# A change to a kernel

A Trainium2 kernel in raw Bass. Each change is traced through the code before it is run; then its result is given, and at the end why.

## The inputs

From the reference program:

~~~python
kernel_name = 'mk_recurrent_d2_jaxref_r8_3ecdf3'
~~~

The reference program's inputs, by name, type and shape:

~~~text
L0_attn_hidden_states: float32 [4, 512, 256]
L0_attn_in_proj_w: float32 [256, 8512]
L0_attn_conv_w: float32 [4352, 4]
L0_attn_conv_b: float32 [4352]
L0_attn_dt_bias: float32 [64]
L0_attn_A_log: float32 [64]
L0_attn_D_param: float32 [64]
L0_attn_norm_w: float32 [4096]
L0_attn_out_proj_w: float32 [4096, 256]
L0_ffn_w_gate_up: float32 [2048, 256]
L0_ffn_w_down: float32 [256, 1024]
L1_attn_Wqkv: float32 [256, 768]
L1_attn_bqkv: float32 [768]
L1_attn_Wo: float32 [256, 256]
L1_attn_bo: float32 [256]
L1_ffn_gate: float32 [256, 32]
L1_ffn_gate_up_proj: float32 [32, 256, 192]
L1_ffn_down_proj: float32 [32, 96, 256]
~~~

## The kernel

This version passes the check below. Parts that the changes do not touch are left out, as marked.

~~~python
import concourse.bass as bass
from concourse import mybir
from contextlib import ExitStack, contextmanager
F32 = mybir.dt.float32
F32R = mybir.dt.float32r
ALU = mybir.AluOpType
ACT = mybir.ActivationFunctionType
AX = mybir.AxisListType
P = 128
BATCH, SEQ, DM = 4, 512, 256
T = BATCH * SEQ
NT = T // P
KT = DM // P
CPB = SEQ // P
HEADS, HD, NS = 64, 64, 128
DI = HEADS * HD
PAIRS = HEADS // 2
DUOS = PAIRS // 2
UNITS = 2 * BATCH
EPS = 1e-5
EXPERTS, TOPK, FW = 32, 4, 96
# ... lines 22 to 28 left out
def phase_semaphores(nc, tag):
    taken = []
    def sem(name):
        taken.append(nc.alloc_semaphore(f"{tag}_{name}"))
        return taken[-1]
    yield sem
    nc.clear_and_free_semaphores(taken)
    nc.all_engine_barrier()
def split_matmuls(pe, out, w_hi, w_lo, x_hi, x_lo, seeded=False, more=False):
    n = len(w_hi)
    part = seeded or more
    for k in range(n):
        pe.matmul(out, w_hi[k], x_hi[k], start=(k == 0 and not seeded), stop=False, skip_group_check=part)
# ... lines 42 to 141 stand in the diff
                q, s = divmod(j - lag, UNITS)
# ... lines 143 to 148 stand in the diff
        slots(k)
    slots(DUOS - 1)
    slots(DUOS)
def even(stage):
    def even_units(k, j):
        if j % 2 == 0:
            stage(k, j)
    return even_units
def odd(stage):
    def odd_units(k, j):
# ... lines 159 to 165 stand in the diff
    STEPS, LAG, R = BATCH * MT, 2, 3
    CH, TILES, RAW, W = 512, 4, 4, 3 * P
    HT = T // 2
    with ExitStack() as ctx:
        sb = lambda n, s, d=F32: ctx.enter_context(nc.sbuf_tensor(f"ffn_{n}", s, d))
        sem = ctx.enter_context(phase_semaphores(nc, "ffn"))
        x = sb("x", [P, NT, DM])
        stats, mv = sb("stats", [P, NT, 6]), sb("mv", [P, NT, 2])
        veps, std, rstd, shift = (sb(n, [P, NT]) for n in ("veps", "std", "rstd", "shift"))
# ... lines 175 to 183 left out
        y, b_t = sb("y", [P, 2, SEQ]), sb("b_t", [P, SEQ])
# ... lines 185 to 187 left out
        last, last_b = sb("last", [P, NT // 2]), dt_t[:, :].rearrange("p (h c) -> p h c", h=HEADS)
# ... lines 189 to 192 left out
        side = [ctx.enter_context(nc.psum_tensor(f"ffn_side{i}", [P, SEQ], F32)) for i in range(2)]
# ... lines 194 to 202 left out
        x_in, raw_in = [sem(f"x_in{b}") for b in range(BATCH)], [sem(f"raw_in{i}") for i in range(RAW)]
        block = ctx.enter_context(nc.Block())
# ... lines 205 to 274 left out
        def _(pool):
            pool.memset(ident[:, :], 0.0).then_inc(const, 1)
            pool.memset(causal[:, :], 1.0).then_inc(const, 1)
            pool.wait_ge(const, 2)
            pool.affine_select(out=ident[:, :], in_=ident[:, :], compare_op=ALU.not_equal, fill=1.0, base=0,
                               pattern=[[-1, P]], channel_multiplier=1).then_inc(const, 1)
            pool.affine_select(out=causal[:, :], in_=causal[:, :], compare_op=ALU.is_ge, fill=0.0, base=0,
                               pattern=[[1, P]], channel_multiplier=-1).then_inc(const, 1)
            pool.memset(blank[:, :], 0.0).then_inc(blank_set, 1)
            pool.memset(keep[:, :], 1.0).then_inc(keep_done, 1)
            pool.wait_ge(keep_done, 1)
            pool.memset(chunks(keep[:, :])[:, :, 0:1], 0.0).then_inc(keep_done, 1)
        @block.tensor
        def _(pe):
            def turn(g):
                pe.wait_ge(xn_even, g + 1)
                pe.wait_ge(xn_odd, g + 1)
                wait(pe, lo_done, g - 1)
                for k in range(KT):
                    for t in range(2):
                        last = pe.transpose(side[g % 2][:, (2 * k + t) * P:(2 * k + t + 1) * P],
                                            x[:, 2 * g + t, k * P:(k + 1) * P], ident[:, :])
                last.then_inc(turned, 1)
# ... lines 298 to 341 left out
            def turn_b(b):
                pe.wait_ge(bc_ready, 2 * b + 2)
                pe.wait_ge(taps, 3 * (2 * b + 2))
                for c in range(CPB):
# ... lines 346 to 353 stand in the diff
                pe.wait_ge(ready, 1)
                for q in range(2):
# ... lines 356 to 379 left out
        def _(act):
# ... lines 381 to 383 left out
            def deviation(i, ts):
                act.wait_ge(veps_done, i + 1)
                act.activation(std[:, ts], veps[:, ts], ACT.Sqrt).then_inc(std_done, 1)
            def odd_tile(g):
                t = 2 * g + 1
                act.wait_ge(shift_done, 1 if g < 2 else 2)
                act.activation(x[:, t, :], x[:, t, :], ACT.Identity, bias=shift[:, t:t + 1], scale=rstd[:, t:t + 1])\
                   .then_inc(xn_odd, 1)
            def high(g):
                act.wait_ge(turned, g + 1)
                act.activation(xt_hi[:, :, g * 2 * P:(g + 1) * 2 * P], side[g % 2][:, :].rearrange("p (k t) -> p k t", k=KT),
                               ACT.Copy).then_inc(hi_done, 1)
# ... lines 396 to 409 left out
            def take_dt(b):
                rows = halves[b // 2][0]
                act.wait_ge(proj_dt, b + 1)
                if b == 0:
                    act.wait_ge(prm_in, 48)
                act.activation(v[rows, b % 2 * SEQ:(b % 2 + 1) * SEQ], side[b % 2][rows, :], ACT.Identity, bias=dp[rows, 0:1])\
                   .then_inc(v_ready, 1)
            def conv_first(b, s):
                act.wait_ge(proj, 2 * b + s + 1)
                wait(act, bc_ready, 2 * (b - 1) + s + 1 if b else 0)
                act.activation(y[:, s, :], side[s][:, :], ACT.Identity, bias=cp[:, s, 4:5], scale=cp[:, s, 3:4])\
                   .then_inc(conv0, 1)
            def conv_silu(b, s):
# ... lines 423 to 429 stand in the diff
                act.wait_ge(xn_even, NT // 2)
                act.wait_ge(turned, NT // 2)
                act.activation(av, v[:, :], ACT.Abs).then_inc(scal["abs"], 1)
                act.wait_ge(scal["abs"], 1)
                act.activation(av, av, ACT.Exp, scale=-1.0).then_inc(scal["exp"], 1)
# ... lines 435 to 497 left out
        def _(dve):
# ... lines 499 to 502 left out
            def statistics(i, b, e):
                ts = slice(b * CPB, e * CPB)
                for t in range(b * CPB, e * CPB):
                    if t % CPB == 0:
                        dve.wait_ge(x_in[t // CPB], 16)
                    dve.bn_stats(stats[:, t, :], x[:, t, :]).then_inc(stats_done, 1)
                dve.wait_ge(stats_done, CPB * (b + e))
                for t in range(b * CPB, e * CPB):
                    dve.bn_aggr(mv[:, t, :], stats[:, t, :]).then_inc(stats_done, 1)
                dve.wait_ge(stats_done, 2 * CPB * e)
                dve.tensor_scalar(veps[:, ts], mv[:, ts, 1], EPS, None, ALU.add).then_inc(veps_done, 1)
# ... lines 514 to 524 left out
            def low(g):
                dve.wait_ge(hi_done, g + 1)
                cols = slice(g * 2 * P, (g + 1) * 2 * P)
                dve.tensor_tensor(xt_lo[:, :, cols], side[g % 2][:, :].rearrange("p (k t) -> p k t", k=KT),
                                  xt_hi[:, :, cols].bitcast(F32), ALU.subtract).then_inc(lo_done, 1)
# ... lines 530 to 538 left out
            def conv_taps(b, s):
                dve.wait_ge(conv0, 2 * b + s + 1)
                for j in range(1, 4):
                    wait(dve, taps, 3 * (2 * b + s) + j - 1 if j > 1 else 0)
                    dve.scalar_tensor_tensor(y[:, s, j:SEQ], side[s][:, 0:SEQ - j], cp[:, s, 3 - j:4 - j], y[:, s, j:SEQ],
# ... lines 544 to 555 stand in the diff
                    dve.wait_ge(tr, 2 * f + q + 1)
                    for i in range(2):
                        src = side[q][:, :].rearrange("p (c i k e) -> p c i k e", c=CPB, i=2, e=2)[:, :, i, :, :]
# ... lines 559 to 620 left out
            for n in range(STEPS):
# ... lines 622 to 642 left out
                if n - 3 in CONV_AT:
                    take_b(CONV_AT[n - 3])
# ... lines 645 to 651 stand in the diff
        sem = ctx.enter_context(phase_semaphores(nc, "ssm"))
        pb = lambda n, s=(SEQ,): ctx.enter_context(nc.psum_tensor(f"ssm_{n}", [P, *s], F32))
        R = 4
        L = UNITS
# ... lines 656 to 658 left out
        prm = sb("prm", [P, L, 6])
# ... lines 660 to 666 stand in the diff
        xs = sb("xs", [P, R, SEQ])
        sg = sb("sg", [P, L, SEQ])
        xdt = sb("xdt", [P, R, SEQ])
        xw = sb("xw", [P, 2, SEQ - P])
        S = sb("S", [P, 2, CPB - 1, P])
        t1 = sb("t1", [P, 2, SEQ - P])
        t2 = sb("t2", [P, R, SEQ])
# ... lines 674 to 679 stand in the diff
                 "tr_done xdt_ready xw_ready d_ready exp_done m_ready yd_done st_done s1_done rec_done yo_done "
                 "t2_done t1_done hs_done h_ready sq_done acc_done out_done oacc_done "
                 "flags_done own_set zeroed relu_done wo_hi_done h_hi_done h_lo_done")
        (w_in, wo_in, w_hi_done, w_ready, wo_ready, x_ready, g_ready, conv0_done, taps_done, gate_done, xs_ready,
         tr_done, xdt_ready, xw_ready, d_ready, exp_done, m_ready, yd_done, st_done, s1_done, rec_done, yo_done,
         t2_done, t1_done, hs_done, h_ready, sq_done, acc_done, out_done, oacc_done,
# ... lines 686 to 697 stand in the diff
        @block.sync
        def _(sp):
            def weights(k, j):
                if j == 0 and not first(k):
                    wait(sp, w_ready, 2 * k - 2)
                    sp.dma_start(w_raw.rearrange("p e k n -> p e (k n)"),
                                 w_dram[bass.ds(2 * k, 2)].rearrange("e p n -> p e n")).then_inc(w_in, 16)
# ... lines 705 to 717 left out
            def cum_rows(k, j):
# ... lines 719 to 724 left out
                sp.dma_start(other[0:2, r, :, :].bitcast(F32), heads.rearrange("e s t -> s e t")).then_inc(other_in[r], 16)
                sp.dma_start(own[2:2 + 2 * CPB, r, :, :].bitcast(F32), heads.rearrange("e s (c t) -> (s c) e t", t=P))\
                  .then_inc(own_in[r], 16)
            def exp_cum(k, j):
                r, b, pair = j % R, j // 2, 2 * k + j % 2
                wait(sp, t1_done, N(k, j) - R)
                for i in range(2):
                    sp.dma_start(er[i * HD:(i + 1) * HD, r, :],
# ... lines 733 to 739 stand in the diff
                c = slice(s * P, (s + 1) * P)
                cols = slice(j // 2 * SEQ, (j // 2 + 1) * SEQ)
# ... lines 742 to 744 left out
                split_matmuls(pe, bank[:, :], [w_hi[:, j % 2, i, c] for i in range(KT)],
                              [w_lo[:, j % 2, i, c] for i in range(KT)], [xt_hi[:, i, cols] for i in range(KT)],
                              [xt_lo[:, i, cols] for i in range(KT)]).then_inc(done, 1)
# ... lines 748 to 766 left out
            def y_diag(k, j):
# ... lines 768 to 780 left out
            def states(k, j):
                n = N(k, j)
                pe.wait_ge(xw_ready, n)
# ... lines 784 to 798 stand in the diff
                n, e = N(k, j), j % 2
# ... lines 800 to 802 left out
                if e == 0:
                    wait(pe, oacc_done, BATCH * k + j // 2)
                for c in range(CPB):
                    cs = slice(c * P, (c + 1) * P)
# ... lines 807 to 814 stand in the diff
                if j < 2 and not first(k):
                    act.wait_ge(w_in, 16 * k)
                    act.wait_ge(g_ready, UNITS * k - 1 + j)
                    act.activation(w_hi[:, j, :, :], w_raw[:, j, :, :], ACT.Copy).then_inc(w_hi_done, 1)
# ... lines 819 to 825 stand in the diff
            def gate(k, j):
# ... lines 827 to 829 left out
                act.activation(sg[:, j, :], pg[:, :], ACT.Silu).then_inc(gate_done, 1)
            def conv_silu(k, j):
                n = N(k, j)
                act.wait_ge(taps_done, 3 * n)
                wait(act, t2_done, n - R)
                act.activation(xs[:, j % R, :], y[:, j % 2, :], ACT.Silu).then_inc(xs_ready, 1)
            def clamp(k, j):
                act.wait_ge(d_ready, N(k, j))
                act.activation(pd[:, :, :], pd[:, :, :], ACT.Relu).then_inc(relu_done, 1)
            def decay(k, j):
                act.wait_ge(relu_done, N(k, j))
                act.activation(pd[:, :, :], pd[:, :, :], ACT.Exp, scale=-1.0).then_inc(exp_done, 1)
            def first_state(k, j):
# ... lines 843 to 853 left out
            def h_high(k, j):
# ... lines 855 to 857 left out
                act.activation(h_hi[:, j % 2, :], h[:, j % R, :], ACT.Copy).then_inc(h_hi_done, 1)
            def squares(k, j):
                n = N(k, j)
# ... lines 861 to 868 stand in the diff
                if j < 2 and not first(k):
                    dve.wait_ge(w_hi_done, 2 * k + j - 1)
                    dve.tensor_tensor(w_lo[:, j, :, :], w_raw[:, j, :, :], w_hi[:, j, :, :].bitcast(F32), ALU.subtract)\
# ... lines 872 to 879 left out
            def conv_taps(k, j):
                n = N(k, j)
                dve.wait_ge(conv0_done, n)
                for i in range(1, 4):
                    if i > 1:
                        dve.wait_ge(taps_done, 3 * (n - 1) + i - 1)
                    dve.scalar_tensor_tensor(y[:, j % 2, i:SEQ], px[:, 0:SEQ - i], prm[:, j, 3 - i:4 - i],
                                             y[:, j % 2, i:SEQ], ALU.mult, ALU.add).then_inc(taps_done, 1)
# ... lines 888 to 894 stand in the diff
                                  pty[:, :].rearrange("p (n d) -> p n d", d=HD),
# ... lines 896 to 906 stand in the diff
                dve.wait_ge(yd_done, n)
# ... lines 908 to 923 left out
            def off_term(k, j):
                n = N(k, j)
                dve.wait_ge(yo_done, n)
                dve.wait_ge(er_in[j % R], 32 * (2 * k + j // R + 1))
                wait(dve, hs_done, n - 2)
                dve.tensor_tensor(t1[:, j % 2, :], ps[:, 0:SEQ - P], er[:, j % R, :], ALU.mult).then_inc(t1_done, 1)
            def add_out(k, j):
                if first(k) and j == 1:
                    dve.wait_ge(zeroed, 1)
                dve.wait_ge(out_done, N(k, j))
# ... lines 934 to 944 stand in the diff
                n = N(k, j)
# ... lines 946 to 967 left out
            def add_squares(k, j):
# ... lines 969 to 1042 stand in the diff
def attention_constants_phase(nc, ident_b, block_b, head_mask, later, ones, count, floor):
    with ExitStack() as ctx:
        sem = ctx.enter_context(phase_semaphores(nc, "ac"))
        s1, s2 = sem("ready"), sem("count")
        ci = ctx.enter_context(nc.sbuf_tensor("ac_ci", [P, CPB], mybir.dt.int32))
        block = ctx.enter_context(nc.Block())
        @block.gpsimd
        def _(pool):
# ... lines 1051 to 1069 left out
        def _(dve):
            dve.wait_ge(s2, 1)
            dve.tensor_copy(count[:, :], ci[:, :]).then_inc(s2, 1)
def attention_phase(nc, xt_hi, xt_lo, w_dram, b_dram, bv_dram, wo_dram, bo_dram, ident, s1_dram, meta, slot_i, xn_d, sorted_d):
    with ExitStack() as ctx:
        sb = lambda n, s, d=F32: ctx.enter_context(nc.sbuf_tensor(f"at_{n}", s, d))
        sem = ctx.enter_context(phase_semaphores(nc, "at"))
# ... lines 1077 to 1079 left out
        later, ones = sb("later", [P, P]), sb("ones", [P, P])
# ... lines 1081 to 1084 left out
        UNITS = HN * CPB
        w_raw = sb("w_raw", [P, KT, W])
        w_hi, w_lo = sb("w_hi", [P, KT, W], F32R), sb("w_lo", [P, KT, W], F32R)
        bias = sb("bias", [P, 2 * KT])
# ... lines 1089 to 1091 left out
        split = sb("split", [P, 4 * KT, SEQ], F32R)
# ... lines 1093 to 1112 left out
        pv = ctx.enter_context(nc.psum_tensor("at_pv", [P, SEQ], F32))
# ... lines 1114 to 1123 left out
        block = ctx.enter_context(nc.Block())
# ... lines 1125 to 1334 left out
            def high(b, m):
                act.wait_ge(full_done, b * 2 * KT + m + 1)
                act.activation((q_hi if m < KT else k_hi)[:, m % KT, :], full[:, m, :], ACT.Copy).then_inc(qk_hi_done, 1)
# ... lines 1338 to 1403 left out
            def low(b, m):
                dve.wait_ge(qk_hi_done, b * 2 * KT + m + 1)
                hi, lo = (q_hi, q_lo) if m < KT else (k_hi, k_lo)
                dve.tensor_tensor(lo[:, m % KT, :], full[:, m, :], hi[:, m % KT, :].bitcast(F32), ALU.subtract)\
                   .then_inc(qk_lo_done, 1)
# ... lines 1409 to 1488 left out
        sb = lambda n, s, d=F32: ctx.enter_context(nc.sbuf_tensor(f"ro_{n}", s, d))
        sem = ctx.enter_context(phase_semaphores(nc, "ro"))
# ... lines 1491 to 1500 left out
        tri, ones = sb("tri", [P, P], BF16), sb("ones", [P, P], BF16)
        one32, padded, ends = sb("one32", [P, EXPERTS]), sb("padded", [P, EXPERTS]), sb("ends", [P, EXPERTS])
# ... lines 1503 to 1512 left out
        w_in, w_hi_done, w_lo_done, product, taken, logits, step, exp_done, keep_done, sel_done, counted, const, stored = map(
            sem, "w_in w_hi_done w_lo_done product taken logits step exp_done keep_done sel_done counted const stored".split())
        block = ctx.enter_context(nc.Block())
        @block.sync
        def _(sp):
            sp.dma_start(wr[:, :, :], wg_dram.rearrange("(k p) n -> p k n", p=P)).then_inc(w_in, 16)
            sp.wait_ge(stored, 2)
            for z in range(2):
                sp.dma_start(expert_d[z], block_i[:, z:z + 1]).then_inc(stored, 16)
            sp.wait_ge(stored, 34)
# ... lines 1523 to 1563 left out
        def _(act):
            act.wait_ge(w_in, 16)
            act.activation(w_hi[:, :, :], wr[:, :, :], ACT.Copy).then_inc(w_hi_done, 1)
            for q in range(4):
                act.wait_ge(product, q + 1)
                act.activation(wt[:, q * SEQ:(q + 1) * SEQ], pw[q][0:EXPERTS, :], ACT.Copy).then_inc(taken, 1)
            act.wait_ge(step, 2)
            act.activation(l[:, :, :], l[:, :, :], ACT.Exp).then_inc(exp_done, 1)
# ... lines 1572 to 1634 left out
def experts_phase(nc, wg_dram, wu_dram, wd_dram, expert_d, rows_d, ident, y_d, x_dram, s_dram, out):
    with ExitStack() as ctx:
        sb = lambda n, s, d=F32: ctx.enter_context(nc.sbuf_tensor(f"moe_{n}", s, d))
        sem = ctx.enter_context(phase_semaphores(nc, "moe"))
# ... lines 1639 to 1641 left out
        RX, RY, EG = 3, 6, 4
        FG, RP = 2, 4
# ... lines 1644 to 1658 left out
        two = lambda n, s: [ctx.enter_context(nc.psum_tensor(f"moe_{n}{i}", s, F32)) for i in range(2)]
        px, ph, pt, py = two("px", [P, KT * P]), two("ph", [P, 2 * FW]), two("pt", [P, P]), two("py", [P, DM])
# ... lines 1661 to 1665 left out
        sent, planes_in = [sem(f"sent{i}") for i in range(RY)], [sem(f"planes_in{i}") for i in range(RP)]
        xs_in, out_sent = [sem(f"xs_in{i}") for i in range(FGROUPS)], [sem(f"out_sent{i}") for i in range(2)]
        block = ctx.enter_context(nc.Block())
# ... lines 1669 to 1820 left out
        def _(pool):
            pool.iota(sid_i[:, :], pattern=[[P, GROUPS * B]], base=1, channel_multiplier=1).then_inc(sid_done, 1)
            pool.wait_ge(sid_done, 1)
            pool.tensor_copy(sid[:, :], sid_i[:, :]).then_inc(sid_done, 1)
            for n in range(BLOCKS):
                g, i = divmod(n, B)
                pool.wait_ge(y_done, n + 1)
                pool.wait_ge(oid_done, g + 1)
                pool.indirect_dma_start(y_d, bass.IndirectOffsetOnAxis(oid[:, g % RX, i:i + 1], axis=0), y[:, n % RY, :], None,
                                        bounds_check=TOPK * T - 1, oob_is_err=False).then_inc(sent[n % RY], 16)
            for q in range(FGROUPS):
                pool.wait_ge(planes_in[q % RP], 64 * (q // RP + 1))
                pool.tensor_tensor(pl[:, q % RP, 2, :], pl[:, q % RP, 2, :], pl[:, q % RP, 3, :], ALU.add).then_inc(far_done, 1)
def recurrent_layers(nc, x, w_xg, w_bcdt, conv_bc, dt_prm, prm, w_out, f0_gate, f0_up, f0_down,
                     w_qkv, b_qk, b_v, w_o, b_o, w_router, f1_gate, f1_up, f1_down, out):
    dram = lambda n, s: nc.dram_tensor(n, s, F32).ap()
    scratch = (dram("cum_rows", [HEADS, BATCH, 2, SEQ]), dram("ecum", [HEADS, T]), dram("last", [HEADS, NT]),
               dram("tables", [P, PAIRS * BATCH * 3 * CPB * 2]))
    gate0, s1, x1, xn1 = (dram(n, [T, DM]) for n in ("gate0", "s1", "x1", "xn1"))
    sorted_d, planes = dram("sorted", [BLOCKS * P, ROW]), dram("planes", [TOPK * T, DM])
    expert_d = nc.dram_tensor("experts", [2, P, 1], mybir.dt.int32).ap()
    with ExitStack() as ctx:
        sb = lambda c, n, s, d=F32: c.enter_context(nc.sbuf_tensor(n, s, d))
        ident, causal = sb(ctx, "ident", [P, P]), sb(ctx, "causal", [P, P])
        feat = ctx.enter_context(ExitStack())
        xt_hi, xt_lo = sb(feat, "xt_hi", [P, KT, T], F32R), sb(feat, "xt_lo", [P, KT, T], F32R)
        with ExitStack() as mamba:
# ... lines 1848 to 1861 stand in the diff
        feat.close()
        experts_phase(nc, f1_gate, f1_up, f1_down, expert_d, sorted_d, ident, planes, x1, s1, out)
# ... lines 1864 to 1901 left out
~~~

## The check

Each version is built for the chip and then run in the instruction-level simulator with its race detector on. The run must end, and the outputs must be finite and agree with the reference within bounds. A version can fail by a data race, a semaphore race, a deadlock, NaN or inf, wrong values, a read of memory that it has not written, or a refusal by the build. The simulator fills memory that was never written with NaN and refuses most reads of bytes that still belong to an earlier tile.

## Change 1, to the kernel above

~~~diff
--- before.py
+++ after.py
@@ -42,100 +42,10 @@
         pe.matmul(out, w_hi[k], x_lo[k], start=False, stop=False, skip_group_check=part)
         last = pe.matmul(out, w_lo[k], x_hi[k], start=False, stop=(k == n - 1 and not more), skip_group_check=part)
     return last
-def layernorm_phase(nc, tag, x_dram, ident, xt_hi, xt_lo, x=None, xn_dram=None):
-    G = 4
-    PAIRT = NT // 2
-    with ExitStack() as ctx:
-        sb = lambda n, s, d=F32: ctx.enter_context(nc.sbuf_tensor(f"{tag}_{n}", s, d))
-        sem = ctx.enter_context(phase_semaphores(nc, tag))
-        loads = x is None
-        if loads:
-            x = sb("x", [P, NT, DM])
-        xn = sb("xn", [P, NT, DM])
-        stats = sb("stats", [P, NT, 6])
-        mv = sb("mv", [P, NT, 2])
-        veps = sb("veps", [P, NT])
-        std = sb("std", [P, NT])
-        rstd = sb("rstd", [P, NT])
-        shift = sb("shift", [P, NT])
-        pt = ctx.enter_context(nc.psum_tensor(f"{tag}_pt", [P, 4, KT, 2 * P], F32))
-        x_in = [sem(f"x_in{g}") for g in range(NT // G)]
-        stats_done, veps_done, std_done = sem("stats_done"), sem("veps_done"), sem("std_done")
-        xn_odd_done = sem("xn_odd_done")
-        xn_done, transposed, hi_done, lo_done = sem("xn_done"), sem("transposed"), sem("hi_done"), sem("lo_done")
-        xn_out = sem("xn_out")
-        block = ctx.enter_context(nc.Block())
-        xv = x_dram.rearrange("(t p) d -> p t d", p=P) if loads else None
-        @block.sync
-        def _(sp):
-            for g in range(NT // G if loads else 0):
-                sp.dma_start(x[:, g * G:(g + 1) * G, :], xv[:, g * G:(g + 1) * G, :]).then_inc(x_in[g], 16)
-            if xn_dram is not None:
-                for g in range(NT // G):
-                    sp.wait_ge(xn_done, (g + 1) * G // 2)
-                    sp.wait_ge(xn_odd_done, (g + 1) * G // 2)
-                    sp.dma_start(xn_dram.rearrange("(t p) d -> p t d", p=P)[:, g * G:(g + 1) * G, :],
-                                 xn[:, g * G:(g + 1) * G, :]).then_inc(xn_out, 16)
-                sp.wait_ge(xn_out, 16 * NT // G)
-        @block.vector
-        def _(dve):
-            for t in range(NT):
-                if loads and t % G == 0:
-                    dve.wait_ge(x_in[t // G], 16)
-                dve.bn_stats(stats[:, t, :], x[:, t, :]).then_inc(stats_done, 1)
-            dve.wait_ge(stats_done, NT)
-            for t in range(NT):
-                dve.bn_aggr(mv[:, t, :], stats[:, t, :]).then_inc(stats_done, 1)
-            dve.wait_ge(stats_done, 2 * NT)
-            dve.tensor_scalar(veps[:, :], mv[:, :, 1], EPS, None, ALU.add).then_inc(veps_done, 1)
-            dve.wait_ge(std_done, 1)
-            dve.reciprocal(rstd[:, :], std[:, :]).then_inc(veps_done, 1)
-            dve.wait_ge(veps_done, 2)
-            dve.scalar_tensor_tensor(shift[:, :], mv[:, :, 0], -1.0, rstd[:, :], ALU.mult, ALU.mult).then_inc(veps_done, 1)
-            def low_part(g):
-                dve.wait_ge(hi_done, g + 1)
-                dve.tensor_tensor(xt_lo[:, :, g * 2 * P:(g + 1) * 2 * P], pt[:, g % 4, :, :],
-                                  xt_hi[:, :, g * 2 * P:(g + 1) * 2 * P].bitcast(F32),
-                                  ALU.subtract).then_inc(lo_done, 1)
-            for g in range(PAIRT):
-                dve.tensor_scalar(xn[:, 2 * g, :], x[:, 2 * g, :], mv[:, 2 * g, 0:1], rstd[:, 2 * g:2 * g + 1],
-                                  ALU.subtract, ALU.mult).then_inc(xn_done, 1)
-                if g:
-                    low_part(g - 1)
-            low_part(PAIRT - 1)
-        @block.tensor
-        def _(pe):
-            for g in range(PAIRT):
-                pe.wait_ge(xn_done, g + 1)
-                pe.wait_ge(xn_odd_done, g + 1)
-                if g >= 4:
-                    pe.wait_ge(lo_done, g - 3)
-                for k in range(KT):
-                    for t in range(2):
-                        last = pe.transpose(pt[:, g % 4, k, t * P:(t + 1) * P],
-                                            xn[:, 2 * g + t, k * P:(k + 1) * P], ident[:, :])
-                last.then_inc(transposed, 1)
-        @block.scalar
-        def _(act):
-            act.wait_ge(veps_done, 1)
-            act.activation(std[:, :], veps[:, :], ACT.Sqrt).then_inc(std_done, 1)
-            act.wait_ge(veps_done, 3)
-            def odd_tile(g):
-                t = 2 * g + 1
-                act.activation(xn[:, t, :], x[:, t, :], ACT.Identity, bias=shift[:, t:t + 1], scale=rstd[:, t:t + 1])\
-                   .then_inc(xn_odd_done, 1)
-            odd_tile(0)
-            odd_tile(1)
-            for g in range(PAIRT):
-                act.wait_ge(transposed, g + 1)
-                act.activation(xt_hi[:, :, g * 2 * P:(g + 1) * 2 * P], pt[:, g % 4, :, :],
-                               ACT.Copy).then_inc(hi_done, 1)
-                if g + 2 < PAIRT:
-                    odd_tile(g + 2)
 def wait(eng, sem, count):
     if not isinstance(count, int) or count > 0:
         eng.wait_ge(sem, count)
-def pipeline(eng, *stages):
+def pipeline(eng, *stages, ends={}):
     def slots(k):
         for j in range(UNITS):
             for stage, lag in stages:
@@ -143,6 +53,9 @@
                 duo = k + q
                 if not isinstance(k, int) or 0 <= duo < DUOS:
                     stage(duo, s)
+            if isinstance(k, int) and k == DUOS:
+                for task, b in ends.get(j, ()):
+                    task(b)
     slots(-1)
     slots(0)
     with eng.Fori(1, DUOS - 1) as k:
@@ -159,7 +72,7 @@
         if j % 2 == 1:
             stage(k, j)
     return odd_units
-def front_phase(nc, x_dram, wg_dram, wu_dram, wd_dram, w_bcdt, conv_bc, dt_prm, ident, causal, xt_hi, xt_lo, b_tok, c_t, cb_m,
+def front_phase(nc, x_dram, wg_dram, wu_dram, wd_dram, w_bcdt, conv_bc, dt_prm, ident, causal, xt_hi, xt_lo, dyn,
                 gate_out, scratch, early, blank, sorted_d, w_xg, first_w):
     rows_d, ecum_d, last_d, tab_d = scratch
     MT = INTER // P
@@ -346,8 +259,8 @@
                     last = pe.transpose(side[0][:, c * P:(c + 1) * P], b_t[:, c * P:(c + 1) * P], ident[:, :])
                 last.then_inc(cbd, 1)
                 for c in range(CPB):
-                    t = slice((b * CPB + c) * P, (b * CPB + c + 1) * P)
-                    last = pe.matmul(side[1][:, c * P:(c + 1) * P], b_t[:, c * P:(c + 1) * P], c_t[:, t], start=True, stop=True)
+                    t = slice(c * P, (c + 1) * P)
+                    last = pe.matmul(side[1][:, t], b_t[:, t], dyn[:, b, 1, t], start=True, stop=True)
                 last.then_inc(cbd, 1)
             def turn_field(f):
                 src, ready = ((dt_t, vec["dt"]), (v, scal["wst"]))[f]
@@ -423,7 +336,7 @@
                 act.wait_ge(taps, 3 * (2 * b + s + 1))
                 if s == 0:
                     wait(act, cbd, 2 * b)
-                act.activation(b_t[:, :] if s == 0 else c_t[:, b * SEQ:(b + 1) * SEQ], y[:, s, :], ACT.Silu).then_inc(bc_ready, 1)
+                act.activation(b_t[:, :] if s == 0 else dyn[:, b, 1, :], y[:, s, :], ACT.Silu).then_inc(bc_ready, 1)
             def rates():
                 act.activation(a_neg[:, :], dp[:, 1:2], ACT.Exp).then_inc(scal["rate"], 1)
                 act.wait_ge(v_ready, BATCH)
@@ -544,12 +457,12 @@
                                              ALU.mult, ALU.add).then_inc(taps, 1)
             def take_b(b):
                 dve.wait_ge(cbd, 2 * b + 1)
-                dve.tensor_copy(b_tok[:, b * CPB:(b + 1) * CPB, :], side[0][:, :].rearrange("p (c n) -> p c n", n=NS))\
+                dve.tensor_copy(dyn[:, b, 0, :], side[0][:, :])\
                    .then_inc(cbe, 1)
             def take_cb(b):
                 dve.wait_ge(cbd, 2 * b + 2)
                 dve.wait_ge(const, 4)
-                dve.tensor_tensor(cb_m[:, b * CPB:(b + 1) * CPB, :], side[1][:, :].rearrange("p (c n) -> p c n", n=P),
+                dve.tensor_tensor(dyn[:, b, 2, :].rearrange("p (c n) -> p c n", n=P), side[1][:, :].rearrange("p (c n) -> p c n", n=P),
                                   causal[:, :].unsqueeze(1).broadcast_to([P, CPB, P]), ALU.mult).then_inc(cbe, 1)
             def take_field(f):
                 for q in range(2):
@@ -645,7 +558,8 @@
                     take_cb(CONV_AT[n - 3])
                 if n in FIELD_AT:
                     take_field(FIELD_AT[n])
-def ssm_phase(nc, xt_hi, xt_lo, w_dram, wo_dram, prm_dram, ident, b_tok, c_t, cb_m, scratch, out_acc, sq_acc, early, first_w):
+def ssm_phase(nc, xt_hi, xt_lo, w_dram, wo_dram, prm_dram, ident, dyn, scratch, out_acc, sq_acc, early, first_w,
+              x_dram, gate_dram, x1_dram, xn_dram):
     rows_d, ecum_d, last_d, tab_d = scratch
     with ExitStack() as ctx:
         sb = lambda n, s, d=F32: ctx.enter_context(nc.sbuf_tensor(f"ssm_{n}", s, d))
@@ -660,7 +574,6 @@
         tab = sb("tab", [P, L, 3, CPB * 2])
         own = sb("own", [P, 2, 2, P], F32R)
         other = sb("other", [P, 2, 2, SEQ], F32R)
-        flags = sb("flags", [P, CPB, P])
         m_t = sb("m_t", [P, R, 2, SEQ])
         er = sb("er", [P, R, SEQ - P])
         y = sb("y", [P, 2, SEQ])
@@ -674,6 +587,7 @@
         h = t2
         h_hi, h_lo = sb("h_hi", [P, 2, SEQ], F32R), sb("h_lo", [P, 2, SEQ], F32R)
         sq = sb("sq", [P, 2, SEQ])
+        flags = sq[:, 0, :].rearrange("p (c t) -> p c t", c=CPB)
         px, pg, pty, ps = (pb(n) for n in ("px", "pg", "pty", "ps"))
         pd, po = pb("pd", (2, SEQ)), pb("po", (CPB * DM,))
         names = ("w_in wo_in w_hi_done w_ready wo_ready x_ready g_ready conv0_done taps_done gate_done xs_ready "
@@ -686,12 +600,23 @@
          flags_done, own_set, zeroed, relu_done, wo_hi_done, h_hi_done, h_lo_done) = map(sem, names.split())
         prm_in, tab_in = ([sem(f"{n}{b}") for b in range(L)] for n in ("prm_in", "tab_in"))
         er_in = [sem(f"er_in{b}") for b in range(R)]
+        ends = ("ones_done sums var_done dev_done rstd_done scaled added stats_done veps_done std_done lrstd_done shift_done "
+                "xn_even xn_odd turned hi_done lo_done sent")
+        (ones_done, sums, var_done, dev_done, rstd_done, scaled, added, stats_done, veps_done, std_done, lrstd_done, shift_done,
+         xn_even, xn_odd, turned, hi_done, lo_done, sent) = map(sem, ends.split())
+        g_in, x_in = ([sem(f"{n}{b}") for b in range(BATCH)] for n in ("g_in", "x_in"))
+        ones, stats, mv = sb("ones", [P, 1]), sb("stats", [P, NT, 6]), sb("mv", [P, NT, 2])
+        var, dev, rstd, veps, std, lrstd, shift = (sb(n, [P, NT]) for n in ("var", "dev", "rstd", "veps", "std", "lrstd", "shift"))
+        g, x = ([dyn[:, b, i:i + 2, :].rearrange("p i (t d) -> p (i t) d", d=DM) for b in range(BATCH)] for i in (0, 2))
+        tiles = lambda b: slice(b * CPB, (b + 1) * CPB)
+        of_batch = lambda dram, b: dram.rearrange("(b t p) d -> b p t d", b=BATCH, p=P)[b]
+        units_of = lambda b: UNITS * (DUOS - 1) + 2 * b + 2
         own_in, other_in = ([sem(f"{n}{b}") for b in range(2)] for n in ("own_in", "other_in"))
         block = ctx.enter_context(nc.Block())
         FLAGS = 1 + 2 + 4
         def N(k, j):
             return UNITS * k + j + 1
-        def turn(k, j):
+        def uses(k, j):
             return k + 1
         def first(k):
             return isinstance(k, int) and k == 0
@@ -733,7 +658,18 @@
                                  ecum_d[bass.ds(2 * pair + i, 1), b * SEQ + P:(b + 1) * SEQ].broadcast_to([HD, SEQ - P]))\
                       .then_inc(er_in[r], 16)
             pipeline(sp, (weights, -6), (out_weights, 0), (tables, 0), (cum_rows, 2), (exp_cum, 2))
+            for b in range(BATCH):
+                sp.wait_ge(yo_done, units_of(b))
+                sp.dma_start(g[b], of_batch(gate_dram, b)).then_inc(g_in[b], 16)
+                sp.dma_start(x[b], of_batch(x_dram, b)).then_inc(x_in[b], 16)
+            for b in range(BATCH):
+                sp.wait_ge(added, b + 1)
+                sp.dma_start(of_batch(x1_dram, b), x[b]).then_inc(sent, 16)
+                sp.wait_ge(xn_even, 2 * (b + 1))
+                sp.wait_ge(xn_odd, 2 * (b + 1))
+                sp.dma_start(of_batch(xn_dram, b), g[b]).then_inc(sent, 16)
             sp.wait_ge(early, 16)
+            sp.wait_ge(sent, 32 * BATCH)
         @block.tensor
         def _(pe):
             def project(k, j, s, bank, done, used, at):
@@ -784,15 +720,14 @@
                 wait(pe, t1_done, n - 1)
                 for c in range(CPB - 1):
                     t = slice(c * P, (c + 1) * P)
-                    last = pe.matmul(ps[:, t], b_tok[:, j // 2 * CPB + c, :], xw[:, j % 2, t], start=True, stop=True)
+                    last = pe.matmul(ps[:, t], dyn[:, j // 2, 0, t], xw[:, j % 2, t], start=True, stop=True)
                 last.then_inc(st_done, 1)
             def y_off(k, j):
                 n = N(k, j)
                 pe.wait_ge(rec_done, 2 * n)
                 pe.wait_ge(s1_done, n)
                 for c in range(1, CPB):
-                    t = (j // 2 * CPB + c) * P
-                    last = pe.matmul(ps[:, (c - 1) * P:c * P], S[:, j % 2, c - 1, :], c_t[:, t:t + P],
+                    last = pe.matmul(ps[:, (c - 1) * P:c * P], S[:, j % 2, c - 1, :], dyn[:, j // 2, 1, c * P:(c + 1) * P],
                                      start=True, stop=True)
                 last.then_inc(yo_done, 1)
             def project_out(k, j):
@@ -807,8 +742,30 @@
                     last = split_matmuls(pe, po[:, c * DM:(c + 1) * DM], [h_hi[:, e, cs]], [h_lo[:, e, cs]],
                                          [wo_hi[:, e, :]], [wo_lo[:, e, :]], seeded=(e == 1 or c % 2 == 1), more=(e == 0))
                 last.then_inc(out_done, 1)
+            def square_sums(b):
+                pe.wait_ge(acc_done, units_of(b))
+                if b == 0:
+                    pe.wait_ge(ones_done, 1)
+                    pe.wait_ge(taps_done, 3 * UNITS * DUOS)
+                for c in range(CPB):
+                    last = pe.matmul(px[:, b * CPB + c:b * CPB + c + 1], sq_acc[:, b, c * P:(c + 1) * P], ones[:, :],
+                                     start=True, stop=True)
+                last.then_inc(sums, 1)
+            def turn(b):
+                for i in range(2):
+                    n = 2 * b + i
+                    pe.wait_ge(xn_even, n + 1)
+                    pe.wait_ge(xn_odd, n + 1)
+                    wait(pe, lo_done, n - 1)
+                    for k in range(KT):
+                        for t in range(2):
+                            last = pe.transpose(pd[:, i, (2 * k + t) * P:(2 * k + t + 1) * P],
+                                                g[b][:, 2 * i + t, k * P:(k + 1) * P], ident[:, :])
+                    last.then_inc(turned, 1)
             pipeline(pe, (project_x, 0), (y_off, 4), (project_gate, 0), (differences, 2), (states, 3), (transposes, 2),
-                     (project_out, 6), (y_diag, 3))
+                     (project_out, 6), (y_diag, 3),
+                     ends={1: [(square_sums, 0)], 3: [(square_sums, 1)], 4: [(square_sums, 2), (turn, 0)],
+                           7: [(turn, 1), (square_sums, 3), (turn, 2), (turn, 3)]})
         @block.scalar
         def _(act):
             def split_high(k, j):
@@ -819,7 +776,7 @@
             def conv_first(k, j):
                 n = N(k, j)
                 act.wait_ge(x_ready, n)
-                act.wait_ge(prm_in[j], 16 * turn(k, j))
+                act.wait_ge(prm_in[j], 16 * uses(k, j))
                 wait(act, xs_ready, n - 2)
                 act.activation(y[:, j % 2, :], px[:, :], ACT.Identity, bias=prm[:, j, 4:5], scale=prm[:, j, 3:4])\
                    .then_inc(conv0_done, 1)
@@ -861,8 +818,30 @@
                 act.wait_ge(h_ready, n)
                 wait(act, acc_done, n - 2)
                 act.activation(sq[:, j % 2, :], h[:, j % R, :], ACT.Square).then_inc(sq_done, 1)
+            def deviation(b):
+                act.wait_ge(var_done, b + 1)
+                act.activation(dev[:, tiles(b)], var[:, tiles(b)], ACT.Sqrt).then_inc(dev_done, 1)
+            def spread(b):
+                act.wait_ge(veps_done, b + 1)
+                act.activation(std[:, tiles(b)], veps[:, tiles(b)], ACT.Sqrt).then_inc(std_done, 1)
+            def odd_tiles(b):
+                act.wait_ge(shift_done, b + 1)
+                for i in (1, 3):
+                    t = b * CPB + i
+                    act.activation(g[b][:, i, :], x[b][:, i, :], ACT.Identity, bias=shift[:, t:t + 1], scale=lrstd[:, t:t + 1])\
+                       .then_inc(xn_odd, 1)
+            def high(b):
+                for i in range(2):
+                    n = 2 * b + i
+                    act.wait_ge(turned, n + 1)
+                    act.activation(xt_hi[:, :, n * 2 * P:(n + 1) * 2 * P], pd[:, i, :].rearrange("p (k t) -> p k t", k=KT),
+                                   ACT.Copy).then_inc(hi_done, 1)
             pipeline(act, (out_weights_high, 0), (even(conv_silu), 2), (odd(gate), 1), (split_high, -1), (conv_first, 0), (odd(conv_silu), 1),
-                     (squares, 5), (h_high, 5), (even(gate), 0), (clamp, 2), (first_state, 3), (decay, 2))
+                     (squares, 5), (h_high, 5), (even(gate), 0), (clamp, 2), (first_state, 3), (decay, 2),
+                     ends={2: [(deviation, 0)], 3: [(deviation, 1)],
+                           4: [(spread, 0), (odd_tiles, 0), (spread, 1), (deviation, 2), (odd_tiles, 1), (high, 0)],
+                           7: [(high, 1), (spread, 2), (deviation, 3), (odd_tiles, 2), (high, 2), (spread, 3), (odd_tiles, 3),
+                               (high, 3)]})
         @block.vector
         def _(dve):
             def split_low(k, j):
@@ -888,7 +867,7 @@
             def x_times_dt(k, j):
                 n = N(k, j)
                 dve.wait_ge(tr_done, n)
-                dve.wait_ge(tab_in[j], 16 * turn(k, j))
+                dve.wait_ge(tab_in[j], 16 * uses(k, j))
                 wait(dve, yd_done, n - R)
                 wait(dve, xw_ready, n - R)
                 dve.tensor_tensor(xdt[:, j % R, :].rearrange("p (n d) -> p n d", d=HD),
@@ -896,11 +875,10 @@
                                   tab[:, j, 0, :].unsqueeze(2).broadcast_to([P, 2 * CPB, HD]), ALU.mult)\
                    .then_inc(xdt_ready, 1)
             def scores(k, j):
-                c = j // 2 * CPB
                 dve.wait_ge(exp_done, N(k, j))
                 wait(dve, yd_done, N(k, j) - R)
                 dve.tensor_tensor(m_t[:, j % R, :, :], pd[:, :, :],
-                                  cb_m[:, c:c + CPB, :].rearrange("p c i -> p (c i)").unsqueeze(1).broadcast_to([P, 2, SEQ]),
+                                  dyn[:, j // 2, 2, :].unsqueeze(1).broadcast_to([P, 2, SEQ]),
                                   ALU.mult).then_inc(m_ready, 1)
             def direct_term(k, j):
                 n = N(k, j)
@@ -934,11 +912,60 @@
                 b = j // 2
                 acc = out_acc[:, b * CPB:(b + 1) * CPB, :].rearrange("p c d -> p (c d)")
                 dve.tensor_tensor(acc, po[:, :], acc, ALU.add).then_inc(oacc_done, 1)
+            def variance(b):
+                dve.wait_ge(sums, b + 1)
+                dve.tensor_scalar(var[:, tiles(b)], px[:, tiles(b)], 1.0 / DI, EPS, ALU.mult, ALU.add).then_inc(var_done, 1)
+            def scale_and_gate(b):
+                dve.wait_ge(dev_done, b + 1)
+                dve.reciprocal(rstd[:, tiles(b)], dev[:, tiles(b)]).then_inc(rstd_done, 1)
+                dve.wait_ge(rstd_done, b + 1)
+                dve.wait_ge(g_in[b], 16)
+                dve.wait_ge(oacc_done, BATCH * (DUOS - 1) + b + 1)
+                for i in range(CPB):
+                    t = b * CPB + i
+                    dve.scalar_tensor_tensor(g[b][:, i, :], out_acc[:, t, :], rstd[:, t:t + 1], g[b][:, i, :], ALU.mult, ALU.mult)\
+                       .then_inc(scaled, 1)
+            def add_input(b):
+                dve.wait_ge(x_in[b], 16)
+                dve.wait_ge(scaled, CPB * (b + 1))
+                dve.tensor_tensor(x[b], x[b], g[b], ALU.add).then_inc(added, 1)
+            def statistics(b):
+                dve.wait_ge(added, b + 1)
+                for i in range(CPB):
+                    dve.bn_stats(stats[:, b * CPB + i, :], x[b][:, i, :]).then_inc(stats_done, 1)
+                dve.wait_ge(stats_done, CPB * (2 * b + 1))
+                for i in range(CPB):
+                    dve.bn_aggr(mv[:, b * CPB + i, :], stats[:, b * CPB + i, :]).then_inc(stats_done, 1)
+                dve.wait_ge(stats_done, CPB * (2 * b + 2))
+                dve.tensor_scalar(veps[:, tiles(b)], mv[:, tiles(b), 1], EPS, None, ALU.add).then_inc(veps_done, 1)
+            def normalise(b):
+                dve.wait_ge(std_done, b + 1)
+                dve.reciprocal(lrstd[:, tiles(b)], std[:, tiles(b)]).then_inc(lrstd_done, 1)
+                dve.wait_ge(lrstd_done, b + 1)
+                dve.scalar_tensor_tensor(shift[:, tiles(b)], mv[:, tiles(b), 0], -1.0, lrstd[:, tiles(b)], ALU.mult, ALU.mult)\
+                   .then_inc(shift_done, 1)
+                for i in (0, 2):
+                    t = b * CPB + i
+                    dve.tensor_scalar(g[b][:, i, :], x[b][:, i, :], mv[:, t, 0:1], lrstd[:, t:t + 1], ALU.subtract, ALU.mult)\
+                       .then_inc(xn_even, 1)
+            def low(b):
+                for i in range(2):
+                    n = 2 * b + i
+                    dve.wait_ge(hi_done, n + 1)
+                    cols = slice(n * 2 * P, (n + 1) * 2 * P)
+                    dve.tensor_tensor(xt_lo[:, :, cols], pd[:, i, :].rearrange("p (k t) -> p k t", k=KT),
+                                      xt_hi[:, :, cols].bitcast(F32), ALU.subtract).then_inc(lo_done, 1)
+            dve.memset(ones[:, :], 1.0).then_inc(ones_done, 1)
             dve.memset(own[:, :, :, :].bitcast(F32), 0.0).then_inc(own_set, 1)
             dve.wait_ge(own_set, 1)
             dve.memset(own[0:2, :, :, :].bitcast(F32), -1.0).then_inc(own_set, 1)
             pipeline(dve, (split_low, -1), (off_term, 4), (out_weights_low, 0), (conv_taps, 0), (x_times_dt, 2), (recurrence, 3), (odd(add_out), 6),
-                     (direct_term, 3), (scores, 2))
+                     (direct_term, 3), (scores, 2),
+                     ends={1: [(variance, 0)], 2: [(scale_and_gate, 0)], 3: [(add_input, 0), (variance, 1)],
+                           4: [(statistics, 0), (scale_and_gate, 1), (add_input, 1), (normalise, 0), (statistics, 1), (variance, 2),
+                               (normalise, 1), (low, 0), (scale_and_gate, 2)],
+                           7: [(add_input, 2), (low, 1), (statistics, 2), (variance, 3), (scale_and_gate, 3), (normalise, 2),
+                               (add_input, 3), (statistics, 3), (low, 2), (normalise, 3), (low, 3)]})
         @block.gpsimd
         def _(pool):
             def x_to_state(k, j):
@@ -969,74 +996,20 @@
                 pool.wait_ge(sq_done, N(k, j))
                 wait(pool, acc_done, N(k, j) - 1)
                 pool.tensor_tensor(sq_acc[:, j // 2, :], sq_acc[:, j // 2, :], sq[:, j % 2, :], ALU.add).then_inc(acc_done, 1)
-            pool.memset(flags[:, :, :], 0.0).then_inc(flags_done, 1)
+            pool.memset(flags, 0.0).then_inc(flags_done, 1)
             for part in range(2):
                 pool.wait_ge(flags_done, 1 + part)
-                pool.affine_select(out=flags[:, :, :], in_=flags[:, :, :], compare_op=ALU.not_equal, fill=1.0,
+                pool.affine_select(out=flags, in_=flags, compare_op=ALU.not_equal, fill=1.0,
                                    base=-2 - part * CPB, pattern=[[-1, CPB], [0, P]], channel_multiplier=1)\
                     .then_inc(flags_done, 1)
             pool.wait_ge(flags_done, FLAGS - 4)
             for r in range(2):
                 for e in range(2):
-                    pool.tensor_copy(other[:, r, e, :], flags[:, :, :].rearrange("p c t -> p (c t)")).then_inc(flags_done, 1)
+                    pool.tensor_copy(other[:, r, e, :], flags.rearrange("p c t -> p (c t)")).then_inc(flags_done, 1)
             pool.memset(out_acc[:, :, :], 0.0).then_inc(zeroed, 1)
             pool.memset(sq_acc[:, :, :], 0.0).then_inc(zeroed, 1)
             pool.wait_ge(zeroed, 2)
             pipeline(pool, (x_to_state, 3), (add_squares, 7), (gated, 5), (add_terms, 4), (h_low, 5))
-def mamba_output_phase(nc, x_dram, gate_dram, out_acc, sq_acc, x, x1_dram):
-    with ExitStack() as ctx:
-        sb = lambda n, s, d=F32: ctx.enter_context(nc.sbuf_tensor(f"mo_{n}", s, d))
-        sem = ctx.enter_context(phase_semaphores(nc, "mo"))
-        g = sb("g", [P, NT, DM])
-        ones = sb("ones", [P, 1])
-        var = sb("var", [P, NT])
-        std = sb("std", [P, NT])
-        rstd = sb("rstd", [P, NT])
-        pv = ctx.enter_context(nc.psum_tensor("mo_pv", [P, NT], F32))
-        ones_done, sums, var_done, std_done = map(sem, "ones_done sums var_done std_done".split())
-        x_in, g_in = [sem(f"x_in{q}") for q in range(4)], [sem(f"g_in{q}") for q in range(4)]
-        rstd_done, scaled, added, stored = map(sem, "rstd_done scaled added stored".split())
-        block = ctx.enter_context(nc.Block())
-        @block.sync
-        def _(sp):
-            for q in range(4):
-                ts = slice(4 * q, 4 * q + 4)
-                sp.dma_start(g[:, ts, :], gate_dram.rearrange("(t p) d -> p t d", p=P)[:, ts, :]).then_inc(g_in[q], 16)
-                sp.dma_start(x[:, ts, :], x_dram.rearrange("(t p) d -> p t d", p=P)[:, ts, :]).then_inc(x_in[q], 16)
-            ov = x1_dram.rearrange("(t p) d -> p t d", p=P)
-            for q in range(4):
-                sp.wait_ge(added, 4 * (q + 1))
-                sp.dma_start(ov[:, 4 * q:4 * q + 4, :], x[:, 4 * q:4 * q + 4, :]).then_inc(stored, 16)
-            sp.wait_ge(stored, 64)
-        @block.tensor
-        def _(pe):
-            pe.wait_ge(ones_done, 1)
-            for t in range(NT):
-                m = pe.matmul(pv[:, t:t + 1], sq_acc[:, t // CPB, (t % CPB) * P:(t % CPB + 1) * P], ones[:, :],
-                              start=True, stop=True)
-            m.then_inc(sums, 1)
-        @block.scalar
-        def _(act):
-            act.wait_ge(var_done, 1)
-            act.activation(std[:, :], var[:, :], ACT.Sqrt).then_inc(std_done, 1)
-        @block.vector
-        def _(dve):
-            dve.memset(ones[:, :], 1.0).then_inc(ones_done, 1)
-            dve.wait_ge(sums, 1)
-            dve.tensor_scalar(var[:, :], pv[:, :], 1.0 / DI, EPS, ALU.mult, ALU.add).then_inc(var_done, 1)
-            dve.wait_ge(std_done, 1)
-            dve.reciprocal(rstd[:, :], std[:, :]).then_inc(rstd_done, 1)
-            dve.wait_ge(rstd_done, 1)
-            for q in range(4):
-                ts = range(4 * q, 4 * q + 4)
-                dve.wait_ge(g_in[q], 16)
-                for t in ts:
-                    dve.scalar_tensor_tensor(g[:, t, :], out_acc[:, t, :], rstd[:, t:t + 1], g[:, t, :], ALU.mult, ALU.mult)\
-                       .then_inc(scaled, 1)
-                dve.wait_ge(x_in[q], 16)
-                for t in ts:
-                    dve.wait_ge(scaled, t + 1)
-                    dve.tensor_tensor(x[:, t, :], x[:, t, :], g[:, t, :], ALU.add).then_inc(added, 1)
 HN, HW = 16, 16
 GROUP = 4
 MASK_SCORE = 10000.0
@@ -1848,14 +1821,12 @@
             early = mamba.enter_context(phase_semaphores(nc, "mamba"))("early")
             blank = sb(mamba, "blank", [P, ROW])
             first_w = [sb(mamba, f"first_{n}", [P, KT * 4 * P], d) for n, d in (("raw", F32), ("hi", F32R), ("lo", F32R))]
-            b_tok, c_t, cb_m = sb(mamba, "b_tok", [P, NT, NS]), sb(mamba, "c_t", [P, T]), sb(mamba, "cb_m", [P, NT, P])
-            front_phase(nc, x, f0_gate, f0_up, f0_down, w_bcdt, conv_bc, dt_prm, ident, causal, xt_hi, xt_lo, b_tok, c_t, cb_m,
+            dyn = sb(mamba, "dyn", [P, BATCH, 4, SEQ])
+            front_phase(nc, x, f0_gate, f0_up, f0_down, w_bcdt, conv_bc, dt_prm, ident, causal, xt_hi, xt_lo, dyn,
                         gate0, scratch, early, blank, sorted_d, w_xg, first_w)
             out_acc, sq_acc = sb(mamba, "out_acc", [P, NT, DM]), sb(mamba, "sq_acc", [P, BATCH, SEQ])
-            ssm_phase(nc, xt_hi, xt_lo, w_xg, w_out, prm, ident, b_tok, c_t, cb_m, scratch, out_acc, sq_acc, early, first_w)
-            x1_sb = sb(mamba, "x1_sb", [P, NT, DM])
-            mamba_output_phase(nc, x, gate0, out_acc, sq_acc, x1_sb, x1)
-            layernorm_phase(nc, "ln1", None, ident, xt_hi, xt_lo, x=x1_sb, xn_dram=xn1)
+            ssm_phase(nc, xt_hi, xt_lo, w_xg, w_out, prm, ident, dyn, scratch, out_acc, sq_acc, early, first_w,
+                      x, gate0, x1, xn1)
         meta, slot_i = sb(feat, "meta", [P, NT, 3 * TOPK]), sb(feat, "slot_i", [P, NT, TOPK], mybir.dt.int32)
         router_phase(nc, xt_hi, xt_lo, w_router, ident, meta, slot_i, expert_d)
         attention_phase(nc, xt_hi, xt_lo, w_qkv, b_qk, b_v, w_o, b_o, ident, s1, meta, slot_i, xn1, sorted_d)
~~~

### Trace

1. Hunks in order:
- `layernorm_phase` is removed.
- `pipeline` gains `ends`, run after the stages of slot j when `k == DUOS` (16).
- The front phase writes `dyn[:, b, 0/1/2, :]` in place of `b_tok`, `c_t` and `cb_m`.
- The ssm phase drops buffer `flags` for a view of `sq[:, 0, :]`. It adds 18+8 semaphores, small statistics tiles, and views `g[b]` = `dyn[:, b, 0:2]` and `x[b]` = `dyn[:, b, 2:4]`.
- `turn(k, j)` becomes `uses`.
- SP gains loads and stores.
- PE gains `square_sums` (bank `px`) and `turn` (banks `pd`).
- ACT gains `deviation`, `spread`, `odd_tiles` and `high`. DVE gains `variance` through `low`.
- `mamba_output_phase` is removed and the caller is rewired.

2. Front layout. `conv_silu` writes C into `dyn[:, b, 1, :]`, `take_b` writes slot 0 and `take_cb` writes slot 2. PE reads `dyn[:, b, 1, t]` for c = 0..3, 128 columns each, the same numbers as the old `c_t[:, t]`. In the ssm phase, `states` reads slot 0, `y_off` slot 1 and `scores` slot 2. Every slot has its writer before a phase barrier. Slot 3 is first written by the x load. Nothing reads it earlier.

3. Does `flags` inside `sq` clash with `squares`? Pool writes and copies it before its pipeline begins. `squares(0,0)` waits on `h_ready`, which Pool's `gated` raises after those copies; the cores work on their own partitions. The view is closed by that wait.

4. Space. `dyn` is 32768 B against 24576 B, `flags` gives back 2048 B, and the statistics add about 964 B. The printed residents in the ssm phase:
- outside: xt 32768, ident and causal 1024, first_w 12288, dyn 32768, out_acc 16384, sq_acc 8192, together 103424.
- inside: about 101252.

The sum is near 204.7 kB of about 212,800 B. The tiles of lines 656 to 658 and `ROW` are left out, so the total cannot be formed. Some risk stays, with no printed fault.

5. Do the loads into `g[b]` and `x[b]` overwrite live data? SP waits `yo_done` ≥ 8·15+2b+2: 122, 124, 126, 128. PE runs `states` before `y_off` for each unit. `y_off` waits `rec_done` ≥ 2n, which DVE raises at lag 3, after `scores` at lag 2. B, C and the mask product of batch b are therefore finished. The merged view `(i t)` has steps 512 = 2·256, so it is legal.

6. Deadlock trial in slot 16. PE j=1 `square_sums(0)` needs `acc_done` 122. Pool reaches unit 1 at j=0, so it passes.
At j=4, DVE `statistics(0)` raises veps 1 and ACT `spread(0)` raises std 1. DVE does `scale_and_gate(1)` (dev 2 from ACT j=3), then `normalise(0)`. ACT `odd_tiles(0)` follows, and PE `turn(0)` gets both counts. DVE `variance(2)` needs sums 3, which PE raised before `turn(0)`. ACT `deviation(2)` precedes `odd_tiles(1)`. DVE `low(0)` needs hi 1 and 2 from ACT `high(0)`. All of these pass.
At j=7, `turn(1)` needs xn 3 and 4 and lo 1 and 2, all met. `low(1)` needs `high(1)`. `variance(3)` needs sums 4 and `deviation(3)` needs var 4. `turn(2)` needs lo 3 and 4, `turn(3)` lo 5 and 6. No cycle appears.

7. Counts. `stats_done` thresholds are 4, 8 for b=0 and 12, 16 for b=1, up to 28, 32. `scaled` is 4(b+1). `oacc_done` 60+b+1 is met by `add_out` at j = 7 (slot 15), 1, 3 and 5 (slot 16), each ahead of its `scale_and_gate`. SP waits 32·4 = 128 on `sent`, from eight stores of 16. The counts agree.

8. Bank `pd`. `turn` for n writes half n%2 after `lo_done` ≥ n-1, so group n-2 has been read by both ACT and DVE. The first `turn` waits `xn_even` ≥ 1, raised by DVE long after the last `scores`. Each half is 512 fp32, one bank. No overlap is left. `high` overwrites `xt_hi` only after `turned`, behind the final projections in PE's order.

9. Bank `px`. Its first reuse waits `taps_done` 384 = 3·8·16, so conv readers are finished. All sixteen sum columns sit in that one bank: `square_sums(b)` writes columns 4b..4b+3 and DVE `variance(b)` reads them. Is the DVE read of batch b ordered against the PE write of batch b+1?
- b=0: between them PE runs `y_off(15,7)` at j=3, waiting `rec_done` ≥ 256. DVE raises that at j=2, behind `variance(0)` at j=1. Ordered.
- b=2: `variance(2)` precedes `normalise(1)` on DVE. PE `turn(1)` waits `xn_even` ≥ 4 before `square_sums(3)`. Ordered.
- b=1: `variance(1)` is in DVE's j=3 list, behind `add_input(0)`, which waits for a DMA on `x_in[0]`. PE finishes `square_sums(1)` at j=3, then at j=4 runs `project_out(15,6)` and `square_sums(2)`.

10. Follow b=1. `project_out(15,6)` has printed wait `oacc_done` ≥ 60+3 = 63, raised by `add_out(15,5)`, a DVE stage of j=3 that precedes the j=3 `ends` list. It says nothing about `variance(1)`. `square_sums(2)` waits `acc_done` ≥ 126, Pool's `add_squares` of unit 5 at j=4. Pool's earlier `add_terms(15,7)` can depend on DVE no later than `off_term(15,7)`, also a j=3 stage. `var_done` and `added` are never waited on by PE. Lines 800 to 802 are left out, but as a shared stage they cannot name the new semaphores.

11. So `square_sums(2)` may write `px` columns 8..11 while DVE reads columns 4..7. The Trainium skill's PSUM page says two engines in one bank and quadrant collide even at disjoint columns. Bytes do not overlap, and `start=True` clears only bits, so values survive if no cycle coincides. The former phase issued all sixteen matmuls before one read, so it had no such pair.

12. `ones` is closed by `ones_done`. `g` is rewritten by `normalise` and `odd_tiles` only after the `added` and `shift_done` chain, and stores of `x[b]` overlap reads alone.

13. Weighing: dependencies, counts and aliasing close. The unordered `px` bank pair of batches 1 and 2 is the one fault found. It is possible on a schedule, and its detection depends on tracking by bank. Space is a lesser risk. The forecast is a PSUM bank conflict, with moderate confidence.

Verdict before the run: it fails with a data race (chance of passing: 47 in 100).

### Result

The version failed with a data race.

~~~text
PsumBankConflict: PSUM bank conflict (core 0): PE WRITE(ssm_px) and the earlier DVE READ(ssm_px) both use PSUM bank 0, partitions 0-31, and nothing orders them: the earlier instruction is DVE instruction #1735 and engine PE is only synchronized with DVE instructions through #1733.
Prior Instruction I-5688 : DVE TensorScalarPtr wait:S[ssm_sums]>=2 out=[dt.float32@ssm_var_set+4:[[16, 128], [1, 4]]] in=[dt.float32@ssm_px_set+4:[[512, 128], [1, 4]], 0.000244140625, 0.00001] op0=AluOpType.mult reverse0=False op1=AluOpType.add reverse1=False apply_transpose=False is_tensor_scalar_addr=False is_scalar_tensor_tensor=False is_tensor_tensor_scan=False negate_second_output=False  update:S[ssm_var_done]++1
Current Instruction I-4062 :  PE Matmult wait:S[ssm_acc_done]>=126 out=[dt.float32@ssm_px_set+8:[[512, 128], [1, 1]]] in=[dt.float32@ssm_ones_set:[[1, 128], [1, 1]], dt.float32@sq_acc_set+1024:[[2048, 128], [1, 128]]] start_tensor_calc=True stop_tensor_calc=True tile_size=(128, 128) tile_position=(0, 0) 
~~~

## Trying a fix

Steps 9 to 11 found it. The DVE read, `ssm_sums`>=2 at `ssm_px`+4, is `variance(1)`, instruction #1735. The PE write at +8, `ssm_acc_done`>=126, is `square_sums(2)`, ordered only through #1733. `square_sums` must wait for the previous batch's `var_done`.

~~~diff
--- before.py
+++ after.py
@@ -745,4 +745,5 @@
             def square_sums(b):
                 pe.wait_ge(acc_done, units_of(b))
+                wait(pe, var_done, b)
                 if b == 0:
                     pe.wait_ge(ones_done, 1)
~~~

`square_sums(b)` now starts after `variance(b-1)` has read bank `px`, for every batch. The new risk is a deadlock. `variance(1)` needs only `square_sums(1)` and the DMAs gated by `yo_done` 122, all ahead of `square_sums(2)`; `variance(2)` comes before the `normalise(1)` that `turn(1)` already awaits. No cycle or extra space appears. A second fault that the stop hid, in the later hand-overs or the left-out lines, is the remaining doubt. Chance of passing: 89 in 100.

The patched version passed the check.

The run confirms that the added wait closes the reported pair and brings no deadlock; the patched version was not run on a chip. It cures the fault. It gives up the overlap of `square_sums(2)` with DVE's work up to `variance(1)`; for b=1 and b=3 other waits already gave the order. "`variance(1)` needs only" is false: ahead of it `scale_and_gate(0)` also waits on `dev_done`, and `add_out(15,5)` on `out_done`.

## Why change 1 failed

The deciding rule is in the message and the Trainium skill's PSUM page: two engines on one bank and quadrant must be ordered, even at disjoint columns. Before the change, `mamba_output_phase` raised `sums` only after its last matmul, and DVE read the bank once after that.

By that page a chip is exposed too. If the accesses coincide, the run ends with `PSUM_COLLISION` and the read mostly returns wrong data (not run here).

The trace in hindsight. The forecast was right, by the right cause. Steps 9 to 11 decided it: 63 = 60+3 from `add_out(15,5)`, 126 = 120+4+2, and the shared bank at columns 4..7 against 8..11 all recount.

Step 3 rested on the unprinted body of `gated`, and step 10 on the unprinted waits of `add_terms`; the message's limit of #1733 settles the latter. Step 4's sum left `ROW` and some tiles open, and the build's success settles that doubt. Step 13's doubt about tracking by bank is settled: the message names bank 0. The patched version, with the same `ends` lists and counts, also bears out the deadlock trial of step 6. The trace named no second fault, and the passing run shows none.

To carry over. When a batched PSUM reduction is split into steps interleaved with its reader, check for every step that the write is ordered, directly or through other waits, after the previous read of that bank and quadrant, even where the columns are disjoint; here the reads of b=0 and b=2 were ordered before the next write by other waits and only the read of b=1 was not.
